# A change to a kernel

A Trainium2 kernel in raw Bass for eight cores. Each change is traced through the code before it is run; then its result is given, and at the end why.

## The inputs

The reference program's inputs, by name, type and shape, before any split over the cores:

~~~text
L0_attn_x: float32 [16, 2048, 1024]
L0_attn_W_r: float32 [1024, 1024]
L0_attn_W_k: float32 [1024, 1024]
L0_attn_W_v: float32 [1024, 1024]
L0_attn_W_w: float32 [1024, 1024]
L0_attn_W_o: float32 [1024, 1024]
L0_attn_u: float32 [16, 64]
L0_attn_tm_r: float32 [1024]
L0_attn_tm_k: float32 [1024]
L0_attn_tm_v: float32 [1024]
L0_attn_tm_w: float32 [1024]
L0_attn_ln_w: float32 [64]
L0_attn_ln_b: float32 [64]
L0_ffn_w_gate: float32 [4096, 1024]
L0_ffn_w_up: float32 [4096, 1024]
L0_ffn_w_down: float32 [1024, 4096]
~~~

## The kernel

This version passes the check below. Parts that the changes do not touch are left out, as marked.

~~~python
import contextlib
import numpy as np
import ml_dtypes
import concourse.bass as bass
import concourse.mybir as mybir
from concourse.bass_utils import run_bass_kernel_spmd
F32 = mybir.dt.float32
F16 = mybir.dt.float16
BF16 = mybir.dt.bfloat16
F8 = mybir.dt.float8e4
AF = mybir.ActivationFunctionType
ALU = mybir.AluOpType
AX = mybir.AxisListType
BQ, T, D, H, DH = 2, 2048, 1024, 16, 64
FF = 4096
NT = 16
SEQ = 8
NG = 32
EPS = 1e-5
RND = 1536.0
C4 = float(np.exp(1e-4))
MIXI = {"w": 0, "r": 1, "k": 2, "v": 3}
NCHUNK = 96
NSTG = 4
NNEG = 2
SUM_TILES = [14, 14, 14, 14, 14, 14, 12]
QNT_TILES = [12, 12, 12, 12, 12, 12, 12, 12]
Q0 = len(SUM_TILES)
LAG = 2
def build():
    nc = bass.Bass("TRN2", target_bir_lowering=False, dynamic_dma_scratch_size=2048)
    ext = lambda n, s, d=F32: nc.dram_tensor(n, s, d, kind="ExternalInput").ap()
    scr = lambda n, s, d: nc.dram_tensor(n, s, d, kind="Internal").ap()
    x_h = ext("x", [BQ * T, D])
    wf_h = {k: ext("w%st" % k, [D, D]) for k in "wrkvo"}
    wg_h, wu_h, wd_h = ext("wgt", [D, FF]), ext("wut", [D, FF]), ext("wdt", [FF, D])
    cf_h = ext("cf", [128, 306])
    cb_h = ext("cb", [128, 322], BF16)
    out_h = nc.dram_tensor("out", [BQ * T, D], F32, kind="ExternalOutput").ap()
    g8_h, u8_h, d8_h = scr("g8", [D, FF], F8), scr("u8", [D, FF], F8), scr("d8", [FF, D], F8)
    x1_h = scr("x1", [BQ * T, D], F32)
    es = contextlib.ExitStack()
    with es:
        def alloc(stack, name, shape, d):
            return stack.enter_context(nc.sbuf_tensor(name, shape, d))
        S = lambda name: es.enter_context(nc.semaphore(name))
        cf = alloc(es, "cf_s", [128, 306], F32)
        cb = alloc(es, "cb_s", [128, 322], BF16)
        wsc = alloc(es, "wsc", [128, 16], F32)
        acc = alloc(es, "acc", [128, NCHUNK], F32)
        ones, cmat, tm, up = cf[:, 0:128], cf[:, 128:258], cf[:, 258:290], cf[:, 290:298]
        lnw, lnb, eps_c, c4_c = [cf[:, 298 + i:299 + i] for i in range(4)]
        one_c = cf[:, 0:1]
        ident, bones = cb[:, 0:128], cb[:, 128:256]
        mstr, hsel = cb[:, 256:320], cb[:, 320:322]
        with contextlib.ExitStack() as ea:
            A = lambda n, s, d: alloc(ea, n, s, d)
            W = {k: A("W" + k, [128, 8, 1024], BF16) for k in "wrkvo"}
            xT = A("xT", [128, 8, 272], BF16)
            dx = A("dx", [128, 8, 256], BF16)
            mixb = [A("mix%d" % i, [128, 8, 256], BF16) for i in range(3)]
            lp = A("lp", [128, 2, 1024], F32)
            e1 = [A("e1_%d" % i, [128, 512], F32) for i in range(2)]
            e2 = [A("e2_%d" % i, [128, 8, 65], F32) for i in range(2)]
            ekb = [A("ek%d" % i, [128, 512], F32) for i in range(2)]
            xin = [A("xin%d" % i, [128, 1024], F32) for i in range(2)]
            xln = [A("xln%d" % i, [128, 1024], BF16) for i in range(2)]
            stg = [A("stg%d" % i, [128, 1024], F32) for i in range(NSTG)]
            neg = [A("neg%d" % i, [128, 1024], BF16) for i in range(NNEG)]
            q8 = [A("q8_%d" % i, [128, 1024], F8) for i in range(2)]
            rr = [A("rr%d" % i, [128, 8, 256], F32) for i in range(2)]
            rt = A("rt", [128, 8, 256], BF16)
            kt = A("kt", [128, 8, 256], BF16)
            re = [A("re%d" % i, [128, 2, 256], BF16) for i in range(2)]
            vv = A("vv", [128, 2, 1024], BF16)
            vb = A("vb", [128, 2, 1024], BF16)
            ktT = A("ktT", [128, 8, 2, 128], BF16)
            sf = [A("sf%d" % i, [128, 1024], BF16) for i in range(2)]
            st = [A("st%d" % i, [128, 512], BF16) for i in range(2)]
            st32 = A("st32", [128, 512], F32)
            osq = [A("osq%d" % i, [128, 512], BF16) for i in range(2)]
            rstd = A("rstd", [128, 512], F32)
            tt = A("tt", [128, 512], F32)
            on = A("on", [128, 8, 256], BF16)
            xr = [A("xres%d" % i, [128, 1024], F32) for i in range(2)]
            bS = A("bS", [128, 32], F32)
            hinv = A("hinv", [128, 32], F32)
            ftr = A("ftr", [128, 8, 4], F32)
            bst = A("bst", [128, 2, 12], F32)
            mv = A("mv", [128, 2, 2], F32)
            rsd = A("rsd", [128, 2], F32)
            nb = A("nb", [128, 2], F32)
            vsum = A("vsum", [128, 2, 16], F32)
        with contextlib.ExitStack() as eb:
            B = lambda n, s, d: alloc(eb, n, s, d)
            wg = B("wg_s", [128, 8, FF], F8)
            wu = B("wu_s", [128, 8, FF], F8)
            wd = B("wd_s", [128, 32, D], F8)
            x1 = [B("x1_%d" % i, [128, 1024], F32) for i in range(4)]
            hh = B("hh", [128, 1024], F32)
            hq = B("hq", [128, 1024], F16)
            hqb = B("hqb", [128, 1024], BF16)
            hqT = [B("hqT%d" % i, [128, 8, 128], BF16) for i in range(2)]
# ... lines 104 to 113 left out
            gu = [B("gu%d" % i, [128, FF], F32) for i in range(2)]
            gq = B("gq", [128, FF], F16)
            gqb = B("gqb", [128, FF], BF16)
            gqT = B("gqT", [128, 32, 128], BF16)
            sil = [B("sil%d" % i, [128, 512], F32) for i in range(2)]
        ps = es.enter_context(nc.psum_tensor("ps", [128, 4096], F32))
        def bank(b, k=1):
            return ps[:, b * 512:(b + k) * 512]
        q_c = [S("q_const%d" % i) for i in range(2)]
        q_W = {k: S("q_W" + k) for k in "wrko"}
        q_stg = [S("q_stg%d" % i) for i in range(NSTG)]
        q_xin = [S("q_xin%d" % i) for i in range(2)]
        q_T = [S("q_T%d" % i) for i in range(2)]
        q_ktT = [S("q_ktT%d" % i) for i in range(2)]
        q_xres = [S("q_xres%d" % i) for i in range(2)]
        q_x1st = [S("q_x1st%d" % i) for i in range(2)]
        q_q8 = [S("q_q8%d" % i) for i in range(2)]
        q_w8 = [S("q_w8%s" % i) for i in "gud"]
        q_x1 = [S("q_x1_%d" % i) for i in range(4)]
        q_out = [S("q_out%d" % i) for i in range(4)]
        s_lnr, s_xln, s_w, s_l, s_re, s_rr, s_E, s_ek, s_v, s_sq, s_rstd, s_abs = [
            S("s_" + k) for k in ("lnr", "xln", "w", "l", "re", "rr", "E", "ek", "v", "sq",
                                  "rstd", "abs")]
        v_lnst, v_nb, v_col, v_mix, v_kt, v_ak, v_b, v_st, v_mask, v_t1, v_on, v_x1 = [
            S("v_" + k) for k in ("lnst", "nb", "col", "mix", "kt", "ak", "b", "st", "mask",
                                  "t1", "on", "x1")]
        v_wv, v_abs, v_acc, v_thr, v_q8 = [S("v_" + k) for k in ("wv", "abs", "acc", "thr", "q8")]
        v_vb, g_neg = S("v_vb"), S("g_neg")
        p_w, p_r, p_args, p_k, p_b, p_v, p_o, p_sc, p_kv, p_far, p_av, p_var, p_wsum = [
            S("p_" + k) for k in ("w", "r", "args", "k", "b", "v", "o", "sc", "kv", "far",
                                  "av", "var", "wsum")]
        p_of = {"w": p_w, "r": p_r, "k": p_k, "v": p_v}
        (s_ln2, s_h, s_sil) = [S("s_" + k) for k in ("ln2", "h", "sil")]
        v_st2, v_nb2, v_gu, v_out = [S("v_" + k) for k in ("st2", "nb2", "gu", "out")]
        p_gate, p_up, p_dn = [S("p_" + k) for k in ("gate", "up", "dn")]
        v_gqb, v_hqb = S("v_gqb"), S("v_hqb")
        q_gT, q_hT = S("q_gT"), S("q_hT")
        def block(h, i):
            return h[(i // 4) * 128:(i // 4 + 1) * 128, (i % 4) * 1024:(i % 4 + 1) * 1024]
        def chunk_src(i):
            j, r = i // 32, i % 32
            return rows(wd_h, r) if j == 2 else block((wg_h, wu_h)[j], r)
        def chunk_dst(i):
            j, r = i // 32, i % 32
            return rows(d8_h, r) if j == 2 else block((g8_h, u8_h)[j], r)
        def rows(h, g):
            return h[g * 128:(g + 1) * 128, :]
        def mixbuf(kind, m):
            return mixb[(4 * m + MIXI[kind]) % 3]
        def wide(w):
            return w.rearrange("(k p) o -> p k o", p=128)
        def sum_range(n):
            a = sum(SUM_TILES[:max(n, 0)])
            return range(a, a + (SUM_TILES[n] if 0 <= n < Q0 else 0))
        def qnt_count(n):
            return QNT_TILES[n - Q0] if Q0 <= n < Q0 + len(QNT_TILES) else 0
        blk = es.enter_context(nc.Block())
        @blk.sync
        def _(sy):
            for i, (dst, src) in enumerate(((cf, cf_h), (cb, cb_h))):
                sy.dma_start(out=dst[:], in_=src).then_inc(q_c[i], 16)
            def load_x(m):
                for g in range(2):
                    if m >= 1:
                        sy.wait_ge(s_xln, 2 * (m - 1) + g + 1)
                    sy.dma_start(out=xin[g][:], in_=rows(x_h, 2 * m + g)).then_inc(q_xin[g], 16)
            def turn_x(m):
                sy.wait_ge(v_col, m + 1)
                for g in range(2):
                    sy.wait_ge(s_xln, 2 * m + g + 1)
                    sy.dma_start_transpose(out=xT[:, :, 16 + 128 * g:144 + 128 * g],
                                           in_=xln[g][:]).then_inc(q_T[g], 16)
            def turn_kt(m):
                for h in range(2):
                    sy.wait_ge(v_kt, 4 * m + 2 * h + 2)
                    if m >= 1:
                        sy.wait_ge(p_kv, 4 * m)
                    sy.dma_start_transpose(
                        out=ktT[:, 4 * h:4 * h + 4, :, :].rearrange("p a b c -> p (a b) c"),
                        in_=kt[:, 4 * h:4 * h + 4, :].rearrange("p a b -> p (a b)")
                        ).then_inc(q_ktT[h], 16)
            def load_xres(n):
                for g in range(2):
                    if n >= 1:
                        sy.wait_ge(q_x1st[g], 16 * n)
                    sy.dma_start(out=xr[g][:], in_=rows(x_h, 2 * n + g)).then_inc(q_xres[g], 16)
            def store_x1(n):
                for g in range(2):
                    sy.wait_ge(v_x1, 4 * n + 2 * g + 2)
                    sy.dma_start(out=rows(x1_h, 2 * n + g), in_=xr[g][:]).then_inc(q_x1st[g], 16)
# ... lines 204 to 218 left out
            for i in range(2):
                sy.wait_ge(q_x1st[i], 16 * NT)
                sy.wait_ge(q_q8[i], 16 * (NCHUNK // 2))
            sy.wait_ge(v_on, 4 * NT)
            sy.wait_ge(p_o, 4 * NT)
# ... lines 224 to 227 left out
            def tr_h(g):
                sy.wait_ge(v_hqb, g + 1)
                if g >= 2:
                    sy.wait_ge(p_up, 8 * (g - 1))
                sy.dma_start_transpose(out=hqT[g % 2][:], in_=hqb[:]).then_inc(q_hT, 16)
            def tr_g(g):
                sy.wait_ge(v_gqb, g + 1)
                if g >= 1:
                    sy.wait_ge(p_dn, g)
                sy.dma_start_transpose(out=gqT[:], in_=gqb[:]).then_inc(q_gT, 16)
# ... lines 238 to 254 left out
            sy.wait_ge(v_out, NG)
            sy.dma_start(out=rows(out_h, NG - 1), in_=x1[(NG - 1) % 4][:]
                         ).then_inc(q_out[(NG - 1) % 4], 16)
            for i in range(4):
                sy.wait_ge(q_out[i], 16 * (NG // 4))
        @blk.gpsimd
        def _(gp):
            def stage(j, src):
                gp.dma_start(out=stg[j % NSTG][:], in_=src).then_inc(q_stg[j % NSTG], 16)
            def staged(j):
                gp.wait_ge(q_stg[j % NSTG], 16 * (j // NSTG + 1))
            def sum_free(i):
                if i < 0:
                    gp.wait_ge(v_wv, 8 + i + 1)
                elif i % 2:
                    gp.wait_ge(v_abs, i // 2 + 1)
                else:
                    gp.wait_ge(s_abs, i // 2 + 1)
            def cut(i):
                staged(8 + NCHUNK + i)
                if i >= NNEG:
                    gp.wait_ge(v_q8, i - NNEG + 1)
                gp.tensor_scalar(neg[i % NNEG][:], stg[i % NSTG][:],
                                 wsc[:, 3 + i // 32:4 + i // 32], None, ALU.is_lt
                                 ).then_inc(g_neg, 1)
            def put(i):
                gp.wait_ge(v_q8, i + 1)
                gp.dma_start(out=chunk_dst(i), in_=q8[i % 2][:]).then_inc(q_q8[i % 2], 16)
                if i + NSTG < NCHUNK:
                    stage(8 + NCHUNK + i + NSTG, chunk_src(i + NSTG))
            gp.dma_start(out=W["w"][:], in_=wide(wf_h["w"])).then_inc(q_W["w"], 16)
            gp.dma_start(out=W["r"][:], in_=wide(wf_h["r"])).then_inc(q_W["r"], 16)
            for c in range(NSTG):
                stage(c, rows(wf_h["v"], c))
            gp.dma_start(out=W["k"][:], in_=wide(wf_h["k"])).then_inc(q_W["k"], 16)
            for c in range(NSTG, 8):
                gp.wait_ge(v_wv, c - NSTG + 1)
                stage(c, rows(wf_h["v"], c))
            gp.dma_start(out=W["o"][:], in_=wide(wf_h["o"])).then_inc(q_W["o"], 16)
            for n in range(NT):
                for i in sum_range(n):
                    sum_free(i - NSTG)
                    stage(8 + i, chunk_src(i))
                if n == Q0:
                    for i in range(NSTG):
                        sum_free(NCHUNK - NSTG + i)
                        stage(8 + NCHUNK + i, chunk_src(i))
                    gp.wait_ge(v_thr, 1)
                a = sum(QNT_TILES[:max(n - Q0, 0)])
                for i in range(a, a + qnt_count(n)):
                    cut(i)
                    if i >= LAG:
                        put(i - LAG)
                if n + 1 == Q0 + len(QNT_TILES):
                    for i in range(NCHUNK - LAG, NCHUNK):
                        put(i)
        @blk.scalar
        def _(sc):
            sums = [0]
            def sum_chunk(n):
                i = sums[0]
                if i in sum_range(n):
                    sc.wait_ge(q_stg[i % NSTG], 16 * ((8 + i) // NSTG + 1))
                    sc.activation(stg[i % NSTG][:], stg[i % NSTG][:], AF.Abs,
                                  accum_out=acc[:, i:i + 1]).then_inc(s_abs, 1)
                    sums[0] += 2
            def ln_rstd(m):
                sc.wait_ge(v_lnst, m + 1)
                sc.activation(rsd[:], mv[:, :, 1], AF.Ln, bias=eps_c)
                sc.drain()
                sc.activation(rsd[:], rsd[:], AF.Exp, scale=-0.5).then_inc(s_lnr, 1)
            def ln_apply(m):
                sc.wait_ge(v_nb, m + 1)
                for g in range(2):
                    if m >= 1:
                        sc.wait_ge(q_T[g], 16 * m)
                    sc.activation(xln[g][:], xin[g][:], AF.Identity, bias=nb[:, g:g + 1],
                                  scale=rsd[:, g:g + 1]).then_inc(s_xln, 1)
            def w_evac(m, u):
                g, hf = u // 2, u % 2
                sc.wait_ge(p_w, 4 * m + u + 1)
                if u == 0 and m >= 1:
                    sc.wait_ge(p_args, 8 * m)
                sc.activation(lp[:, g, hf * 512:(hf + 1) * 512], bank(u % 2), AF.Exp, scale=-1.0
                              ).then_inc(s_w, 1)
                if hf:
                    sc.drain()
                    sc.activation(lp[:, g, :], lp[:, g, :], AF.Ln, bias=c4_c, scale=C4
                                  ).then_inc(s_l, 1)
            def r_evac(m, u):
                sc.wait_ge(p_r, 4 * m + u + 1)
                if u == 0 and m >= 2:
                    sc.wait_ge(v_on, 4 * (m - 1))
                sc.activation(rr[m % 2][:, 2 * u:2 * u + 2, :].rearrange("p a b -> p (a b)"),
                              bank(u % 2), AF.Exp, scale=-1.0).then_inc(s_re, 1)
            def r_fin(m, h):
                r = rr[m % 2][:, 4 * h:4 * h + 4, :].rearrange("p a b -> p (a b)")
                sc.drain()
                sc.activation(r, r, AF.Ln, bias=one_c)
                sc.drain()
                sc.activation(r, r, AF.Exp, scale=-1.0).then_inc(s_rr, 1)
            def decay(m, rc):
                p = rc // 2
                sc.wait_ge(p_args, 8 * m + rc + 1)
                if rc % 2 == 0 and 4 * m + p >= 2:
                    sc.wait_ge(v_ak, 4 * m + p - 1)
                a = bank(2 + rc % 2)[:, 0:260].rearrange("p (c t) -> p c t", t=65)
                h = rc % 2
                sc.activation(e1[p % 2][:, h * 256:(h + 1) * 256].rearrange("p (c t) -> p c t", t=64),
                              a[:, :, 0:64], AF.Exp)
                sc.activation(e2[p % 2][:, 4 * h:4 * h + 4, :], a, AF.Exp, scale=-1.0
                              ).then_inc(s_E, 1)
            def ek(m, p):
                sc.wait_ge(p_k, 4 * m + p + 1)
                for h in range(2):
                    sc.activation(ekb[p % 2][:, h * 256:(h + 1) * 256],
                                  bank(4 + p % 2)[:, h * 256:(h + 1) * 256], AF.Exp,
                                  bias=up[:, 2 * p + h:2 * p + h + 1]).then_inc(s_ek, 1)
            def v_evac(m, u):
                g, hf = u // 2, u % 2
                sc.wait_ge(p_v, 4 * m + u + 1)
                if u == 0 and m >= 1:
                    sc.wait_ge(p_av, 4 * m)
                    sc.wait_ge(v_vb, 2 * m)
                sc.activation(vv[:, g, hf * 512:(hf + 1) * 512], bank(u % 2), AF.Copy
                              ).then_inc(s_v, 1)
            def square(n, c):
                sc.wait_ge(p_av, 4 * n + c + 1)
                if 4 * n + c >= 2:
                    sc.wait_ge(p_var, 4 * n + c - 1)
                sc.activation(osq[c % 2][:], bank(6 + c % 2), AF.Square).then_inc(s_sq, 1)
            def rs(n, c):
                k = 4 * n + c
                sc.wait_ge(p_var, k + 1)
                if k >= 1:
                    sc.wait_ge(v_t1, k)
                sc.activation(rstd[:], bank(5), AF.Ln, bias=eps_c, scale=1.0 / DH)
                sc.drain()
                sc.activation(rstd[:], rstd[:], AF.Exp, scale=-0.5).then_inc(s_rstd, 1)
            def unit(m, i):
                if m < NT:
                    if i < 4:
                        w_evac(m, i)
                    else:
                        r_evac(m, i - 4)
                    if i == 5:
                        r_fin(m, 0)
            def part_a(n):
                for c in range(4):
                    unit(n + 1, 2 * c)
                    if c >= 1:
                        rs(n, c - 1)
                    square(n, c)
                    unit(n + 1, 2 * c + 1)
                    if c < 3:
                        sum_chunk(n)
                rs(n, 3)
            def part_b(n):
                m = n + 1
                if m < NT:
                    for p in range(4):
                        decay(m, 2 * p)
                        decay(m, 2 * p + 1)
                        if p == 0:
                            r_fin(m, 1)
                        ek(m, p)
                        sum_chunk(n)
                    for u in range(4):
                        v_evac(m, u)
                    if m + 2 < NT:
                        ln_rstd(m + 2)
                        ln_apply(m + 2)
            for i in range(2):
                sc.wait_ge(q_c[i], 16)
            ln_rstd(0)
            ln_apply(0)
            for i in range(8):
                unit(0, i)
            ln_rstd(1)
            ln_apply(1)
            part_b(-1)
            for n in range(NT):
                part_a(n)
                part_b(n)
            def ln2(g):
                sc.wait_ge(v_st2, g + 1)
                sc.activation(rs2[:, 0:1], mv2[:, 1:2], AF.Ln, bias=eps_c)
                sc.drain()
                sc.activation(rs2[:, 1:2], rs2[:, 0:1], AF.Exp, scale=-0.5).then_inc(s_ln2, 1)
            def h_apply(g):
                sc.wait_ge(v_nb2, g + 1)
                sc.activation(hh[:], x1[g % 4][:], AF.Identity, bias=nb2[:, 0:1],
                              scale=rs2[:, 1:2]).then_inc(s_h, 1)
            def silu(g, fc):
                k = 8 * g + fc
                sc.wait_ge(p_gate, k + 1)
                if k >= 2:
                    sc.wait_ge(v_gu, k - 1)
                sc.activation(sil[fc % 2][:], bank(fc % 2), AF.Silu,
                              scale=dqg[:, g % 2:g % 2 + 1]).then_inc(s_sil, 1)
            for g in range(2):
                ln2(g)
# ... lines 457 to 459 left out
            for g in range(NG):
                for fc in range(8):
                    if g + 1 < NG:
                        silu(g + 1, fc)
                    if fc == 2 and g + 2 < NG:
                        ln2(g + 2)
                    if fc == 4 and g + 2 < NG:
                        h_apply(g + 2)
        @blk.vector
        def _(v):
            qn = [0, 0]
            sums = [1]
            def sum_chunk(n):
                i = sums[0]
                if i in sum_range(n):
                    v.wait_ge(q_stg[i % NSTG], 16 * ((8 + i) // NSTG + 1))
                    v.tensor_reduce(acc[:, i:i + 1], stg[i % NSTG][:], axis=AX.X, op=ALU.add,
                                    apply_absolute_value=True).then_inc(v_abs, 1)
                    sums[0] += 2
            def q_chunk(n, last=False):
                if not last:
                    sum_chunk(n)
                    if qn[1] >= qnt_count(n):
                        return
                    qn[1] += 1
                    if n == Q0 and qn[1] <= LAG:
                        return
                i = qn[0]
                v.wait_ge(g_neg, i + 1)
                if i >= 2:
                    v.wait_ge(q_q8[i % 2], 16 * (i // 2))
                v.scalar_tensor_tensor(q8[i % 2][:], stg[i % NSTG][:], wsc[:, i // 32:i // 32 + 1],
                                       neg[i % NNEG][:], ALU.is_gt, ALU.subtract, saturate=False
                                       ).then_inc(v_q8, 1)
                qn[0] += 1
            def center_v():
                for c in range(8):
                    v.wait_ge(q_stg[c % NSTG], 16 * (c // NSTG + 1))
                    w3 = stg[c % NSTG][:].rearrange("p (h j) -> p h j", j=64)
                    v.reduce_sum(vsum[:, c % 2, :], w3, axis=AX.X)
                    v.drain()
                    v.scalar_tensor_tensor(W["v"][:, c, :].rearrange("p (h j) -> p h j", j=64),
                                           vsum[:, c % 2, :].unsqueeze(2).broadcast_to((128, 16, 64)),
                                           -1.0 / 64, w3, ALU.mult, ALU.add).then_inc(v_wv, 1)
            def w_total():
                v.wait_ge(s_abs, NCHUNK // 2)
                v.drain()
                v.reduce_sum(wsc[:, 12:15], acc[:].rearrange("p (j c) -> p j c", j=3), axis=AX.X
                             ).then_inc(v_acc, 1)
            def w_scales():
                v.wait_ge(p_wsum, 1)
                v.tensor_scalar(wsc[:, 9:12], ps[:, 7 * 512:7 * 512 + 3], 1.0 / (FF * D), 1e-5,
                                ALU.mult, ALU.max)
                v.drain()
                v.tensor_scalar(wsc[:, 0:3], wsc[:, 9:12], 0.5, None, ALU.mult)
                v.tensor_scalar(wsc[:, 3:6], wsc[:, 9:12], -0.5, None, ALU.mult)
                v.tensor_scalar(wsc[:, 6:9], wsc[:, 9:12], 1.0 / 127.0, None, ALU.mult)
                v.drain()
                v.engine_nop().then_inc(v_thr, 1)
            def ln_stats(m):
                for g in range(2):
                    v.wait_ge(q_xin[g], 16 * (m + 1))
                    for hf in range(2):
                        v.bn_stats(bst[:, g, 6 * hf:6 * hf + 6], xin[g][:, 512 * hf:512 * (hf + 1)])
                v.drain()
                v.bn_aggr(mv[:, 0, :], bst[:, 0, :])
                v.bn_aggr(mv[:, 1, :], bst[:, 1, :])
                v.drain()
                v.engine_nop().then_inc(v_lnst, 1)
            def ln_nb(m):
                v.wait_ge(s_lnr, m + 1)
                if m >= 1:
                    v.wait_ge(s_xln, 2 * m)
                v.scalar_tensor_tensor(nb[:], mv[:, :, 0], -1.0, rsd[:], ALU.mult, ALU.mult
                                       ).then_inc(v_nb, 1)
            def column(m):
                if m % SEQ == 0:
                    v.memset(xT[:, :, 15:16], 0.0).then_inc(v_col, 1)
                else:
                    v.tensor_copy(xT[:, :, 15:16], xT[:, :, 271:272]).then_inc(v_col, 1)
            def delta(m):
                for g in range(2):
                    v.wait_ge(q_T[g], 16 * (m + 1))
                v.tensor_sub(dx[:], xT[:, :, 16:272], xT[:, :, 15:271])
                v.drain()
            def mix(kind, m, a, b):
                i = MIXI[kind]
                if 4 * m + i >= 3 and a == 0:
                    pk, pn = "wrkv"[(4 * m + i - 3) % 4], (4 * m + i - 3) // 4
                    v.wait_ge(p_of[pk], 4 * (pn + 1))
                dst = mixbuf(kind, m)
                for dc in range(a, b):
                    v.scalar_tensor_tensor(dst[:, dc, :], dx[:, dc, :],
                                           tm[:, i * 8 + dc:i * 8 + dc + 1],
                                           xT[:, dc, 15:271], ALU.mult, ALU.add
                                           ).then_inc(v_mix, 1)
# ... lines 556 to 576 left out
            def factors():
                h3 = hinv[:].rearrange("p (a b) -> p a b", b=4)
                v.drain()
                v.tensor_mul(ftr[:, :, 1:4], h3[:, :, 0:3], h3[:, :, 1:4])
                v.tensor_copy(ftr[:, :, 0:1], h3[:, :, 0:1])
                v.drain()
            def b_copy(m):
                v.wait_ge(p_b, 4 * m + 4)
                if m >= 1:
                    v.wait_ge(v_vb, 2 * m)
                v.tensor_copy(bS[:], bank(6)[:, 0:32]).then_inc(v_b, 1)
            def times_b(m):
                v.wait_ge(v_b, m + 1)
                if m >= 1:
                    v.wait_ge(p_av, 4 * m)
                for g in range(2):
                    v.wait_ge(s_v, 4 * m + 2 * g + 2)
                    v.tensor_tensor(
                        vb[:, g, :].rearrange("p (h j) -> p h j", j=64),
                        vv[:, g, :].rearrange("p (h j) -> p h j", j=64),
                        bS[:, 16 * g:16 * g + 16].unsqueeze(2).broadcast_to((128, 16, 64)),
                        ALU.mult).then_inc(v_vb, 1)
            def by_head(t):
                return t.rearrange("p (a b) -> p a b", a=8)
# ... lines 601 to 619 left out
            def mask(n, g):
                v.wait_ge(p_sc, 2 * n + g + 1)
                if n >= 1:
                    v.wait_ge(p_av, 4 * (n - 1) + 2 * g + 2)
                v.tensor_mul(sf[g][:].rearrange("p (h t) -> p h t", t=64),
                             bank(2, 2).rearrange("p (h t) -> p h t", t=64),
                             mstr.unsqueeze(1).broadcast_to((128, 16, 64))).then_inc(v_mask, 1)
            def norm1(n, c):
                v.wait_ge(s_rstd, 4 * n + c + 1)
                if 4 * n + c >= 1:
                    v.wait_ge(v_on, 4 * n + c)
                v.scalar_tensor_tensor(tt[:], bank(6 + c % 2), lnw, rstd[:], ALU.mult, ALU.mult
                                       ).then_inc(v_t1, 1)
            def norm2(n, c):
                if c == 0 and n >= 1:
                    v.wait_ge(p_o, 4 * n)
                v.wait_ge(v_t1, 4 * n + c + 1)
                v.scalar_tensor_tensor(on[:, :, c * 64:(c + 1) * 64], by_head(tt[:]), lnb,
                                       rr[n % 2][:, :, c * 64:(c + 1) * 64], ALU.add, ALU.mult
                                       ).then_inc(v_on, 1)
            def o_add(n, u):
                g, hf = u // 2, u % 2
                v.wait_ge(p_o, 4 * n + u + 1)
                if hf == 0:
                    v.wait_ge(q_xres[g], 16 * (n + 1))
                cols = slice(hf * 512, (hf + 1) * 512)
                v.tensor_add(xr[g][:, cols], xr[g][:, cols], bank(u % 2)).then_inc(v_x1, 1)
            def part_a(n):
                m = n + 1
                if n == Q0:
                    w_total()
                state(n, 0)
                mask(n, 0)
                for c in range(4):
# ... lines 654 to 658 left out
                    kind, a = "kkvv"[c], 4 * (c % 2)
                    if m < NT:
                        mix(kind, m, a, a + 2)
                    if c >= 1:
                        norm2(n, c - 1)
                    if m < NT:
                        mix(kind, m, a + 2, a + 4)
                    if n == Q0 and c == 0:
                        w_scales()
                    q_chunk(n)
                if m + 1 < NT:
                    v.drain()
                    column(m + 1)
            def part_b(n):
                m = n + 1
                if m < NT:
                    ak_pair(m, 0)
                if n >= 0:
                    norm1(n, 3)
                    norm2(n, 3)
                if m < NT:
                    q_chunk(n)
                    for p in range(1, 4):
                        ak_pair(m, p)
                        q_chunk(n)
                    factors()
                    b_copy(m)
                    if m + 2 < NT:
                        ln_stats(m + 2)
                    q_chunk(n)
                    if m + 1 < NT:
                        delta(m + 1)
                        mix("w", m + 1, 0, 8)
                    if m + 2 < NT:
                        ln_nb(m + 2)
                if n >= 0:
                    for u in range(4):
                        o_add(n, u)
                        if m + 1 < NT:
                            mix("r", m + 1, 2 * u, 2 * u + 2)
                        if u < 3:
                            q_chunk(n)
                elif m + 1 < NT:
                    mix("r", m + 1, 0, 8)
                if m < NT:
                    times_b(m)
                if n + 1 == Q0 + len(QNT_TILES):
                    for i in range(LAG):
                        q_chunk(n, True)
                qn[1] = 0
            for i in range(2):
                v.wait_ge(q_c[i], 16)
            ln_stats(0)
            ln_nb(0)
            column(0)
            delta(0)
            mix("w", 0, 0, 8)
# ... lines 716 to 727 left out
            def stats2(g):
                v.wait_ge(q_x1[g % 4], 16 * (g // 4 + 1))
                v.bn_stats(bst2[:, 0:6], x1[g % 4][:, 0:512])
                v.bn_stats(bst2[:, 6:12], x1[g % 4][:, 512:1024])
                v.drain()
                v.bn_aggr(mv2[:], bst2[:]).then_inc(v_st2, 1)
            def nbias2(g):
                v.wait_ge(s_ln2, g + 1)
                v.scalar_tensor_tensor(nb2[:, 0:1], mv2[:, 0:1], -1.0, rs2[:, 1:2], ALU.mult,
                                       ALU.mult).then_inc(v_nb2, 1)
            def h_quant(g):
                i = g % 2
# ... lines 740 to 753 left out
                v.drain()
                v.tensor_scalar(hqb[:], hq[:], -RND, None, ALU.add).then_inc(v_hqb, 1)
            def prod(g, fc):
                k = 8 * g + fc
                v.wait_ge(p_up, k + 1)
                v.wait_ge(s_sil, k + 1)
                dst = gu[g % 2][:, fc * 512:(fc + 1) * 512]
                v.scalar_tensor_tensor(dst, bank(2 + fc % 2), dqu[:, g % 2:g % 2 + 1],
                                       sil[fc % 2][:], ALU.mult, ALU.mult).then_inc(v_gu, 1)
                v.drain()
                v.reduce_max(gmx[:, fc:fc + 1], dst, axis=AX.X, apply_absolute_value=True)
            def g_quant(g):
# ... lines 766 to 781 left out
                v.drain()
                v.tensor_scalar(gqb[:], gq[:], -RND, None, ALU.add).then_inc(v_gqb, 1)
            def final(g):
                v.wait_ge(p_dn, g + 1)
                v.scalar_tensor_tensor(x1[g % 4][:], bank(4, 2), dqd[:, g % 2:g % 2 + 1],
                                       x1[g % 4][:], ALU.mult, ALU.add).then_inc(v_out, 1)
            for g in range(2):
                stats2(g)
# ... lines 790 to 808 left out
        def _(t):
# ... lines 810 to 846 left out
            def unit(m, i):
                if m < NT:
                    if i < 4:
                        w_unit(m, i)
                    else:
                        r_unit(m, i - 4)
            def args(m, rc):
                if rc == 0:
                    t.wait_ge(s_l, 2 * (m + 1))
                if rc >= 2:
                    t.wait_ge(s_E, 8 * m + rc - 1)
                elif m >= 1:
                    t.wait_ge(v_mask, 2 * m)
                for g in range(2):
                    i = t.matmul(bank(2 + rc % 2)[:, g * 130:(g + 1) * 130],
                                 lp[:, g, rc * 128:(rc + 1) * 128], cmat, start=True, stop=True)
                i.then_inc(p_args, 1)
# ... lines 864 to 884 left out
            def b_pair(m, p):
                t.wait_ge(v_ak, 4 * m + p + 1)
                if p == 0 and m >= 1:
                    t.wait_ge(v_t1, 4 * (m - 1) + 3)
                for h in range(2):
                    for g in range(2):
                        c = 16 * g + 2 * (2 * p + h)
                        i = t.matmul(bank(6)[:, c:c + 2], re[p % 2][:, h, g * 128:(g + 1) * 128],
                                     hsel, start=True, stop=True)
                i.then_inc(p_b, 1)
# ... lines 895 to 927 left out
            def part(b, rb, h):
                return ps[rb:rb + 64, b * 512 + h * 64:b * 512 + (h + 1) * 64]
# ... lines 930 to 958 left out
            def av(n, c):
                g, rb = c // 2, 64 * (c % 2)
                tok = slice(c * 64, (c + 1) * 64)
                t.wait_ge(v_mask, 2 * n + g + 1)
                t.wait_ge(v_vb, 2 * n + g + 1)
                if c == 0:
                    t.wait_ge(v_b, n + 1)
# ... lines 966 to 969 left out
                if n == Q0 and c == 1:
                    t.wait_ge(v_thr, 1)
                far = 64 - rb
                def carried(hp, rc):
                    return t.matmul(part(6 + c % 2, hp, rc),
                                    st[c % 2][hp:hp + 64, rc * 64:rc * 64 + 64],
                                    rt[hp:hp + 64, rc, tok], start=(rc == 0), stop=False,
                                    tile_position=(hp, hp))
                def within(hp, rc):
                    h = slice((2 * rc + hp // 64) * 64, (2 * rc + hp // 64 + 1) * 64)
                    t.matmul(part(6 + c % 2, hp, rc), vv[rb:rb + 64, g, h],
                             sf[g][rb:rb + 64, hp * 8 + rc * 64:hp * 8 + rc * 64 + 64],
                             start=False, stop=False, tile_position=(rb, hp))
                    return t.matmul(part(6 + c % 2, hp, rc), vb[rb:rb + 64, g, h],
                                    ident[rb:rb + 64, rb:rb + 64], start=False, stop=(rc == 7),
                                    tile_position=(rb, hp))
                for rc in range(8):
# ... lines 987 to 990 left out
                    within(rb, rc)
                t.wait_ge(p_far, 4 * n + c + 1)
                for rc in range(8):
                    i = within(far, rc)
                i.then_inc(p_av, 1)
            def var(n, c):
                t.wait_ge(s_sq, 4 * n + c + 1)
                if c >= 1:
                    t.wait_ge(s_rstd, 4 * n + c)
                t.matmul(bank(5), bones, osq[c % 2][:], start=True, stop=True).then_inc(p_var, 1)
            def w_sums():
                t.wait_ge(v_acc, 1)
                t.wait_ge(v_t1, 4 * Q0)
                t.matmul(ps[:, 7 * 512:7 * 512 + 3], ones, wsc[:, 12:15], start=True, stop=True
                         ).then_inc(p_wsum, 1)
            def part_a(n):
                front(n, 0)
                for c in range(4):
                    kv(n, c)
                    if n == Q0 and c == 0:
                        w_sums()
                    unit(n + 1, 2 * c)
# ... lines 1013 to 1019 left out
            def part_b(n):
                m = n + 1
                if m < NT:
                    args(m, 0)
                    args(m, 1)
                    for p in range(4):
                        k_pair(m, p)
                        if p < 3:
                            args(m, 2 * p + 2)
                            args(m, 2 * p + 3)
                        if p >= 1:
                            b_pair(m, p - 1)
                    v_unit(m, 0)
                    b_pair(m, 3)
                    for u in range(1, 4):
                        v_unit(m, u)
                if n >= 0:
                    for u in range(4):
                        o_unit(n, u)
# ... lines 1039 to 1044 left out
            def gate_up(g, fc):
                k = 8 * g + fc
                if fc == 0:
                    t.wait_ge(q_hT, 16 * (g + 1))
                if k >= 2:
                    t.wait_ge(v_gu, k - 1)
                for b, w, done in ((fc % 2, wg, p_gate), (2 + fc % 2, wu, p_up)):
                    for kc in range(8):
                        i = t.matmul(bank(b), hqT[g % 2][:, kc, :],
                                     w[:, kc, fc * 512:(fc + 1) * 512],
                                     start=(kc == 0), stop=(kc == 7))
                    i.then_inc(done, 1)
            def down(g):
                t.wait_ge(q_gT, 16 * (g + 1))
                if g >= 1:
                    t.wait_ge(v_out, g)
                for hf in range(2):
                    for kc in range(32):
                        i = t.matmul(bank(4 + hf), gqT[:, kc, :],
                                     wd[:, kc, hf * 512:(hf + 1) * 512],
                                     start=(kc == 0), stop=(kc == 31))
                i.then_inc(p_dn, 1)
# ... lines 1067 to 1072 left out
            for g in range(NG):
# ... lines 1074 to 1076 left out
                down(g)
    return nc
def _prep_inputs(ip):
    f = lambda k: np.asarray(ip[k], np.float32)
    x = f("L0_attn_x")
    cf = np.zeros((128, 306), np.float32)
    cf[:, 0:128] = 1.0
    s = np.arange(128)[:, None]
    for j in range(2):
        t = np.arange(65)[None, :]
        cf[:, 128 + 65 * j:193 + 65 * j] = (s // 64 == j) * np.where(s % 64 >= t, 0.5, -0.5)
    for m, k in enumerate(["tm_w", "tm_r", "tm_k", "tm_v"]):
        cf[:, 258 + 8 * m:266 + 8 * m] = f("L0_attn_" + k).reshape(8, 128).T
    cf[:, 290:298] = f("L0_attn_u").reshape(8, 128).T
    cf[:, 298] = np.tile(f("L0_attn_ln_w"), 2)
    cf[:, 299] = np.tile(f("L0_attn_ln_b"), 2)
    cf[:, 300], cf[:, 301] = EPS, C4
    cb = np.zeros((128, 322), np.float32)
    cb[:, 0:128] = np.eye(128)
    cb[:, 128:256] = s // 64 == np.arange(128)[None, :] // 64
    cb[:, 256:320] = np.arange(64)[None, :] > s % 64
    cb[:, 320:322] = s // 64 == np.arange(2)[None, :]
    tr = lambda k: np.ascontiguousarray(f(k).T)
    base = {
        "wwt": tr("L0_attn_W_w"), "wrt": tr("L0_attn_W_r"), "wkt": tr("L0_attn_W_k"),
        "wvt": tr("L0_attn_W_v"), "wot": tr("L0_attn_W_o"),
        "wgt": tr("L0_ffn_w_gate"), "wut": tr("L0_ffn_w_up"), "wdt": tr("L0_ffn_w_down"),
        "cf": cf, "cb": cb.astype(ml_dtypes.bfloat16),
    }
    return [dict(base, x=np.ascontiguousarray(x[2 * c:2 * c + 2]).reshape(BQ * T, D))
            for c in range(8)]
def kernel(**inputs):
    in_maps = _prep_inputs(inputs)
    nc = build()
    res = run_bass_kernel_spmd(nc, in_maps, core_ids=list(range(8)))
    return np.concatenate([r["out"].reshape(BQ, T, D) for r in res.results], axis=0
                          ).astype(np.float32)
~~~

## The check

Each version is built for the chip and then run in the instruction-level simulator with its race detector on. The run must end, and the outputs must be finite and agree with the reference within bounds. A version can fail by a data race, a semaphore race, a deadlock, NaN or inf, wrong values, a read of memory that it has not written, or a refusal by the build. The simulator fills memory that was never written with NaN and refuses most reads of bytes that still belong to an earlier tile. The race detector takes semaphore waits and drains, with what follows from them, as order. Queue order serves between TensorE's matmuls and transposes, except in the row-tile case below; on another engine it does not order a compute instruction's write after an earlier compute instruction's read, whatever the distance. It also counts as data races, when nothing orders them, two engines on one PSUM bank and 32-partition quadrant, reads included; two matmuls from different row tiles of one tiling mode into one bank and quadrant; and two Pool instructions in which different Q7 cores both read or both write the same 16 partitions, the cores being counted from each operand's start partition. A wait on an engine's compute instruction covers its earlier compute instructions. Most reads of SBUF or PSUM bytes last written under another tensor's name are refused, padding included.

## Change 1, to the kernel above

~~~diff
--- before.py
+++ after.py
@@ -22,11 +22,12 @@
 MIXI = {"w": 0, "r": 1, "k": 2, "v": 3}
 NCHUNK = 96
 NSTG = 4
-NNEG = 2
+NRND = 3
 SUM_TILES = [14, 14, 14, 14, 14, 14, 12]
 QNT_TILES = [12, 12, 12, 12, 12, 12, 12, 12]
 Q0 = len(SUM_TILES)
 LAG = 2
+DLAG = 1
 def build():
     nc = bass.Bass("TRN2", target_bir_lowering=False, dynamic_dma_scratch_size=2048)
     ext = lambda n, s, d=F32: nc.dram_tensor(n, s, d, kind="ExternalInput").ap()
@@ -47,10 +48,9 @@
         cf = alloc(es, "cf_s", [128, 306], F32)
         cb = alloc(es, "cb_s", [128, 322], BF16)
         wsc = alloc(es, "wsc", [128, 16], F32)
-        acc = alloc(es, "acc", [128, NCHUNK], F32)
         ones, cmat, tm, up = cf[:, 0:128], cf[:, 128:258], cf[:, 258:290], cf[:, 290:298]
         lnw, lnb, eps_c, c4_c = [cf[:, 298 + i:299 + i] for i in range(4)]
-        one_c = cf[:, 0:1]
+        one_c, rnd_c, neg_c = cf[:, 0:1], cf[:, 302:303], cf[:, 303:304]
         ident, bones = cb[:, 0:128], cb[:, 128:256]
         mstr, hsel = cb[:, 256:320], cb[:, 320:322]
         with contextlib.ExitStack() as ea:
@@ -66,7 +66,7 @@
             xin = [A("xin%d" % i, [128, 1024], F32) for i in range(2)]
             xln = [A("xln%d" % i, [128, 1024], BF16) for i in range(2)]
             stg = [A("stg%d" % i, [128, 1024], F32) for i in range(NSTG)]
-            neg = [A("neg%d" % i, [128, 1024], BF16) for i in range(NNEG)]
+            rw = [A("rw%d" % i, [128, 1024], F16) for i in range(NRND)]
             q8 = [A("q8_%d" % i, [128, 1024], F8) for i in range(2)]
             rr = [A("rr%d" % i, [128, 8, 256], F32) for i in range(2)]
             rt = A("rt", [128, 8, 256], BF16)
@@ -78,7 +78,7 @@
             sf = [A("sf%d" % i, [128, 1024], BF16) for i in range(2)]
             st = [A("st%d" % i, [128, 512], BF16) for i in range(2)]
             st32 = A("st32", [128, 512], F32)
-            osq = [A("osq%d" % i, [128, 512], BF16) for i in range(2)]
+            osq = A("osq", [128, 512], BF16)
             rstd = A("rstd", [128, 512], F32)
             tt = A("tt", [128, 512], F32)
             on = A("on", [128, 8, 256], BF16)
@@ -90,7 +90,8 @@
             mv = A("mv", [128, 2, 2], F32)
             rsd = A("rsd", [128, 2], F32)
             nb = A("nb", [128, 2], F32)
-            vsum = A("vsum", [128, 2, 16], F32)
+            acc = q8[0][:].bitcast(F32)
+            vsum = q8[1][:].bitcast(F32)[:, 0:32].rearrange("p (a h) -> p a h", a=2)
         with contextlib.ExitStack() as eb:
             B = lambda n, s, d: alloc(eb, n, s, d)
             wg = B("wg_s", [128, 8, FF], F8)
@@ -138,7 +139,7 @@
             S("v_" + k) for k in ("lnst", "nb", "col", "mix", "kt", "ak", "b", "st", "mask",
                                   "t1", "on", "x1")]
         v_wv, v_abs, v_acc, v_thr, v_q8 = [S("v_" + k) for k in ("wv", "abs", "acc", "thr", "q8")]
-        v_vb, g_neg = S("v_vb"), S("g_neg")
+        v_vb, v_rw, s_rw, s_q8 = [S(k) for k in ("v_vb", "v_rw", "s_rw", "s_q8")]
         p_w, p_r, p_args, p_k, p_b, p_v, p_o, p_sc, p_kv, p_far, p_av, p_var, p_wsum = [
             S("p_" + k) for k in ("w", "r", "args", "k", "b", "v", "o", "sc", "kv", "far",
                                   "av", "var", "wsum")]
@@ -261,8 +262,6 @@
         def _(gp):
             def stage(j, src):
                 gp.dma_start(out=stg[j % NSTG][:], in_=src).then_inc(q_stg[j % NSTG], 16)
-            def staged(j):
-                gp.wait_ge(q_stg[j % NSTG], 16 * (j // NSTG + 1))
             def sum_free(i):
                 if i < 0:
                     gp.wait_ge(v_wv, 8 + i + 1)
@@ -270,18 +269,13 @@
                     gp.wait_ge(v_abs, i // 2 + 1)
                 else:
                     gp.wait_ge(s_abs, i // 2 + 1)
-            def cut(i):
-                staged(8 + NCHUNK + i)
-                if i >= NNEG:
-                    gp.wait_ge(v_q8, i - NNEG + 1)
-                gp.tensor_scalar(neg[i % NNEG][:], stg[i % NSTG][:],
-                                 wsc[:, 3 + i // 32:4 + i // 32], None, ALU.is_lt
-                                 ).then_inc(g_neg, 1)
+            def refill(i):
+                if i + NSTG < NCHUNK:
+                    gp.wait_ge(s_rw, i + 1)
+                    stage(8 + NCHUNK + i + NSTG, chunk_src(i + NSTG))
             def put(i):
-                gp.wait_ge(v_q8, i + 1)
+                gp.wait_ge(s_q8, i + 1)
                 gp.dma_start(out=chunk_dst(i), in_=q8[i % 2][:]).then_inc(q_q8[i % 2], 16)
-                if i + NSTG < NCHUNK:
-                    stage(8 + NCHUNK + i + NSTG, chunk_src(i + NSTG))
             gp.dma_start(out=W["w"][:], in_=wide(wf_h["w"])).then_inc(q_W["w"], 16)
             gp.dma_start(out=W["r"][:], in_=wide(wf_h["r"])).then_inc(q_W["r"], 16)
             for c in range(NSTG):
@@ -299,10 +293,9 @@
                     for i in range(NSTG):
                         sum_free(NCHUNK - NSTG + i)
                         stage(8 + NCHUNK + i, chunk_src(i))
-                    gp.wait_ge(v_thr, 1)
                 a = sum(QNT_TILES[:max(n - Q0, 0)])
                 for i in range(a, a + qnt_count(n)):
-                    cut(i)
+                    refill(i)
                     if i >= LAG:
                         put(i - LAG)
                 if n + 1 == Q0 + len(QNT_TILES):
@@ -310,7 +303,7 @@
                         put(i)
         @blk.scalar
         def _(sc):
-            sums = [0]
+            sums, qn = [0], [0, 0]
             def sum_chunk(n):
                 i = sums[0]
                 if i in sum_range(n):
@@ -318,6 +311,28 @@
                     sc.activation(stg[i % NSTG][:], stg[i % NSTG][:], AF.Abs,
                                   accum_out=acc[:, i:i + 1]).then_inc(s_abs, 1)
                     sums[0] += 2
+            def q_chunk(n):
+                if qn[1] >= qnt_count(n):
+                    return
+                i = qn[0]
+                if i == 0:
+                    sc.wait_ge(v_thr, 1)
+                sc.wait_ge(q_stg[i % NSTG], 16 * ((8 + NCHUNK + i) // NSTG + 1))
+                if i >= NRND:
+                    sc.wait_ge(s_q8, i - NRND + 1)
+                sc.activation(rw[i % NRND][:], stg[i % NSTG][:], AF.Identity, bias=rnd_c,
+                              scale=wsc[:, i // 32:i // 32 + 1]).then_inc(s_rw, 1)
+                if i >= LAG:
+                    q_put(i - LAG)
+                qn[0] += 1
+                qn[1] += 1
+            def q_put(i):
+                sc.wait_ge(v_rw, i + 1)
+                if i >= 2:
+                    sc.wait_ge(q_q8[i % 2], 16 * (i // 2))
+                sc.activation(q8[i % 2][:], rw[i % NRND][:], AF.Identity, bias=neg_c,
+                              saturate=False
+                              ).then_inc(s_q8, 1)
             def ln_rstd(m):
                 sc.wait_ge(v_lnst, m + 1)
                 sc.activation(rsd[:], mv[:, :, 1], AF.Ln, bias=eps_c)
@@ -380,9 +395,9 @@
                               ).then_inc(s_v, 1)
             def square(n, c):
                 sc.wait_ge(p_av, 4 * n + c + 1)
-                if 4 * n + c >= 2:
-                    sc.wait_ge(p_var, 4 * n + c - 1)
-                sc.activation(osq[c % 2][:], bank(6 + c % 2), AF.Square).then_inc(s_sq, 1)
+                if 4 * n + c >= 1:
+                    sc.wait_ge(p_var, 4 * n + c)
+                sc.activation(osq[:], bank(6 + c % 2), AF.Square).then_inc(s_sq, 1)
             def rs(n, c):
                 k = 4 * n + c
                 sc.wait_ge(p_var, k + 1)
@@ -408,6 +423,8 @@
                     unit(n + 1, 2 * c + 1)
                     if c < 3:
                         sum_chunk(n)
+                    if c >= 1:
+                        q_chunk(n)
                 rs(n, 3)
             def part_b(n):
                 m = n + 1
@@ -419,11 +436,20 @@
                             r_fin(m, 1)
                         ek(m, p)
                         sum_chunk(n)
+                        q_chunk(n)
                     for u in range(4):
                         v_evac(m, u)
+                        if u == 1:
+                            q_chunk(n)
                     if m + 2 < NT:
                         ln_rstd(m + 2)
                         ln_apply(m + 2)
+                    for i in range(4):
+                        q_chunk(n)
+                if n + 1 == Q0 + len(QNT_TILES):
+                    for i in range(NCHUNK - LAG, NCHUNK):
+                        q_put(i)
+                qn[1] = 0
             for i in range(2):
                 sc.wait_ge(q_c[i], 16)
             ln_rstd(0)
@@ -482,15 +508,12 @@
                     if qn[1] >= qnt_count(n):
                         return
                     qn[1] += 1
-                    if n == Q0 and qn[1] <= LAG:
+                    if n == Q0 and qn[1] <= DLAG:
                         return
                 i = qn[0]
-                v.wait_ge(g_neg, i + 1)
-                if i >= 2:
-                    v.wait_ge(q_q8[i % 2], 16 * (i // 2))
-                v.scalar_tensor_tensor(q8[i % 2][:], stg[i % NSTG][:], wsc[:, i // 32:i // 32 + 1],
-                                       neg[i % NNEG][:], ALU.is_gt, ALU.subtract, saturate=False
-                                       ).then_inc(v_q8, 1)
+                v.wait_ge(s_rw, i + 1)
+                v.tensor_scalar(rw[i % NRND][:], rw[i % NRND][:], RND - 1.0, RND + 1.0, ALU.max,
+                                ALU.min).then_inc(v_rw, 1)
                 qn[0] += 1
             def center_v():
                 for c in range(8):
@@ -504,15 +527,14 @@
             def w_total():
                 v.wait_ge(s_abs, NCHUNK // 2)
                 v.drain()
-                v.reduce_sum(wsc[:, 12:15], acc[:].rearrange("p (j c) -> p j c", j=3), axis=AX.X
+                v.reduce_sum(wsc[:, 12:15], acc[:, 0:NCHUNK].rearrange("p (j c) -> p j c", j=3), axis=AX.X
                              ).then_inc(v_acc, 1)
             def w_scales():
                 v.wait_ge(p_wsum, 1)
                 v.tensor_scalar(wsc[:, 9:12], ps[:, 7 * 512:7 * 512 + 3], 1.0 / (FF * D), 1e-5,
                                 ALU.mult, ALU.max)
                 v.drain()
-                v.tensor_scalar(wsc[:, 0:3], wsc[:, 9:12], 0.5, None, ALU.mult)
-                v.tensor_scalar(wsc[:, 3:6], wsc[:, 9:12], -0.5, None, ALU.mult)
+                v.reciprocal(wsc[:, 0:3], wsc[:, 9:12])
                 v.tensor_scalar(wsc[:, 6:9], wsc[:, 9:12], 1.0 / 127.0, None, ALU.mult)
                 v.drain()
                 v.engine_nop().then_inc(v_thr, 1)
@@ -665,7 +687,8 @@
                         mix(kind, m, a + 2, a + 4)
                     if n == Q0 and c == 0:
                         w_scales()
-                    q_chunk(n)
+                    if c >= 1:
+                        q_chunk(n)
                 if m + 1 < NT:
                     v.drain()
                     column(m + 1)
@@ -689,6 +712,7 @@
                     if m + 1 < NT:
                         delta(m + 1)
                         mix("w", m + 1, 0, 8)
+                    q_chunk(n)
                     if m + 2 < NT:
                         ln_nb(m + 2)
                 if n >= 0:
@@ -703,7 +727,7 @@
                 if m < NT:
                     times_b(m)
                 if n + 1 == Q0 + len(QNT_TILES):
-                    for i in range(LAG):
+                    for i in range(DLAG):
                         q_chunk(n, True)
                 qn[1] = 0
             for i in range(2):
@@ -997,7 +1021,7 @@
                 t.wait_ge(s_sq, 4 * n + c + 1)
                 if c >= 1:
                     t.wait_ge(s_rstd, 4 * n + c)
-                t.matmul(bank(5), bones, osq[c % 2][:], start=True, stop=True).then_inc(p_var, 1)
+                t.matmul(bank(5), bones, osq[:], start=True, stop=True).then_inc(p_var, 1)
             def w_sums():
                 t.wait_ge(v_acc, 1)
                 t.wait_ge(v_t1, 4 * Q0)
@@ -1090,7 +1114,7 @@
     cf[:, 290:298] = f("L0_attn_u").reshape(8, 128).T
     cf[:, 298] = np.tile(f("L0_attn_ln_w"), 2)
     cf[:, 299] = np.tile(f("L0_attn_ln_b"), 2)
-    cf[:, 300], cf[:, 301] = EPS, C4
+    cf[:, 300], cf[:, 301], cf[:, 302], cf[:, 303] = EPS, C4, RND, -RND
     cb = np.zeros((128, 322), np.float32)
     cb[:, 0:128] = np.eye(128)
     cb[:, 128:256] = s // 64 == np.arange(128)[None, :] // 64
~~~

### Trace

1. The hunks, in order.
 - Constants: `NNEG` goes; `NRND = 3` and `DLAG = 1` come.
 - Tensors: `acc` and `vsum` become fp32 views of `q8[0]` and `q8[1]`; `neg` (2 BF16) becomes `rw` (3 F16); `osq` goes from two buffers to one; `rnd_c`, `neg_c` are cf columns 302 and 303.
 - Semaphores: `g_neg` goes; `v_rw`, `s_rw`, `s_q8` come.
 - Pool: `cut` becomes `refill`; `put` waits `s_q8`; the `v_thr` wait goes.
 - Scalar: new `q_chunk` and `q_put`, 12 call sites, a tail; `square` waits for one variance earlier.
 - Vector: `q_chunk` clamps `rw`; one call leaves part_a at c=0, one joins part_b before `ln_nb`; `wsc[:, 0:3]` becomes a reciprocal, `wsc[:, 3:6]` is no longer written.
 - TensorE reads `osq[:]`; the host fills the two cf columns.

2. Space, in bytes per partition. The five W take 81920; xT 4352, dx 4096, mix 12288, lp 8192, e1 4096, e2 4160, ek 4096, xin 8192, xln 4096, stg 16384: 151872. neg 4096, q8 2048, rr 16384, rt 4096, kt 4096, re 2048, vv, vb, ktT and sf 16384, st 2048, st32 2048, osq 2048: 207168. rstd 2048, tt 2048, on 4096, xr 8192: 223552. The small ones add 640, giving 224192, and the outer four 2316: 226508. The change is +6144 −4096 −1024 −384 −128 = +512, so 227020. 224 KiB less the 2048 scratch that the kernel asks for is 227328. It fits by at most 308, and rounding each small tensor up to 32 bytes costs about 116.

3. Are the aliased bytes safe? `q8[0]` is 1024 bytes, so `acc` is 256 floats and 96 are used; `vsum` uses 128 bytes of `q8[1]`. Each is a view of its own `q8` tensor, so no other name writes the bytes in phase A. All 96 columns are written (scalar even, vector odd) before `w_total`, which has `v.wait_ge(s_abs, NCHUNK // 2)` and a drain. The first `q8[0]` write is `q_put(0)`. Scalar passed `sc.wait_ge(v_thr, 1)` at i=0, and `v_thr` follows `p_wsum`, which follows `v_acc`. That chain covers the `acc` read, and `vsum`, whose last use in `center_v` lies much earlier on vector before the same drains.

4. Staging slots. Chunk i uses stage number 104+i, and 104 is a multiple of 4, so the slot is i%4. Scalar waits `16 * ((8 + NCHUNK + i) // NSTG + 1)`: i=0 waits 432, i=4 waits 448, i=95 waits 800 on slot 3 (numbers 3..199, 50 loads). `refill(i)` reloads the slot only after `s_rw >= i + 1`, and scalar is then the only reader. The first four loads sit behind `sum_free(92..95)`.

5. The `rw` ring. Scalar writes `rw[i % 3]` after `s_q8 >= i - 2`, thus after `q_put(i-3)` completed. That one waited `v_rw >= i - 2`, so vector's in-place clamp there is done too. i=3: waits 1, and `q_put(0)` was issued within call 2. i=95: waits 93, and `q_put(92)` came in call 94. Vector's clamp waits `s_rw >= i + 1`. No same-engine reuse is left to queue order.

6. The `q8` ring. `q_put(i)` waits `q_q8[i % 2] >= 16 * (i // 2)`: i=2 waits 16 on slot 0, i=95 waits 752 on slot 1. Each slot has one DMA in flight, since `put(i)` follows `s_q8 >= i + 1`. The Pool order is refill(i), put(i-2); scalar call i raises `s_rw` first and then issues `q_put(i-2)`, so Pool never needs a later scalar call. The total is 48 per slot, which sync's phase-end wait expects; that wait also implies all `rw` and `stg` reads are over before phase B.

7. Call counts. Scalar: part_a 3, the p loop 4, u==1 one, the tail 4: 12 per tile. Eight tiles (n=7..14) give 96, then `q_put(94)` and `q_put(95)` at n=14. Vector: part_a 3, part_b 1+3+1+1+3 = 9: 12. At n=7 the first call returns, so 11, then 7×12 = 84, then one last call: 96. At n=14, m=15 is still below NT, so no call is lost.

8. Can scalar and vector wait on each other? Scalar call j needs vector call j−1 (clamp K+j−2); vector call j needs scalar call j−1. Scalar places: c1, c2, c3, ek0..ek3, after v_evac 1, then four after `ln_apply`. Vector places: c1, c2, c3, after `norm2(n,3)`, ak1..ak3, after `ln_stats`, before `ln_nb`, o_add 0..2.
 - Call 4 on scalar needs vector 3, behind `ak_pair(m,0)` and `norm1(n,3)`; ek0 and `rs(n,3)` come earlier on scalar.
 - Scalar 7 needs vector 6, behind ak3, whose decay and ek inputs were issued before scalar 6. The body of `ak_pair` is left out.
 - The tight spot: `ln_apply(m+2)` needs `v_nb`, raised by `ln_nb` after vector call 8. That needs scalar call 7, which stands before `ln_rstd`. It closes.
 - Scalar 8 then needs vector 7, and 9 needs vector 8, both before `ln_nb`; scalar 10 and 11 need o_add 0 and 1, whose banks the v_evacs freed earlier. Bodies of `o_unit` and part of tensor's part_a are not printed.
 - Across tiles, scalar 0 needs the previous vector 11, which needs the previous scalar 10.

9. Did moving vector's sums starve a stage? Scalar sum a needs vector sum a−3; vector sum a needs scalar a−2. With vector's seven now at c1..ak3 and scalar's at c0..p3, scalar 3 (after ek0) needs vector 0 (c1), and the next tile's 0 needs vector 4. Seven fit in 12 calls, and all finish in tile 6, so `w_total` at n=7 is met.

10. Single `osq`. `square(n,c)` waits `p_var >= 4n+c`; `rs(n,c-1)`, or `rs(n-1,3)` for c=0, already waited the same value earlier on scalar. No new cycle arises, and the TensorE read is over before the rewrite.

11. Values. w/s + 1536 in F16 has spacing 1 between 1024 and 2048, so the store rounds to an integer. The clamp gives 1535..1537, and subtracting 1536 leaves −1, 0, 1, exact in fp8. Scalar computes in fp32 with one fused multiply-add, as the Trainium skill states on its ScalarE page, so only weights within about 1e-4 of ±0.5 could flip. The reciprocal reads `wsc[:, 9:12]` after a drain, and `wsc[:, 6:9]` is unchanged. Columns 302 and 303 are within 306 and filled.

12. Operands. Scalar writes SBUF with [128,1] scale and bias; vector's F16 clamp has immediates. Whether `activation` accepts `saturate=False`, and how the fp32 `bitcast` view is treated, the Trainium skill does not say; nothing printed refuses either.

13. Weighing. No fault was found. The riskiest new access is the scalar write of `q8[0]` over `acc`, closed by `sc.wait_ge(v_thr, 1)`; the riskiest wait is vector's extra call before `ln_nb`, closed by scalar's call at `u == 1`. The forecast is a pass, with doubt left on the builder's view of the new operands and on unprinted bodies.

Verdict before the run: it passes the check (chance of passing: 85 in 100).

### Result

The version passed the check.

## Why change 1 passed

A near version deadlocked:

~~~text
DeadlockException: Deadlock detected!
simulate(): machine quiescent with 5 timeline(s) still parked — deadlock:
  Core 0: DVE waits for ACT, ACT waits for DVE.
  Core 0: DVE is stuck at I-6384 (EventSemaphore, just before kernel.py:550): s_lnr (Sem133) is 10 and must be >= 11. ACT I-2550 (Activation, kernel.py:339) would add 1, but comes 22 instructions after I-2528, where ACT is stuck; 5 more instructions would add to it.
  Core 0: ACT is stuck at I-2528 (EventSemaphore, just before kernel.py:332): v_rw (Sem163) is 7 and must be >= 8. DVE I-6394 (TensorScalarPtr, kernel.py:510) would add 1, but comes 10 instructions after I-6384, where DVE is stuck; 88 more instructions would add to it.
[cut]
~~~

From that version to this one:

~~~diff
--- before.py
+++ after.py
@@ -28,4 +28,5 @@
 Q0 = len(SUM_TILES)
 LAG = 2
+DLAG = 1
 def build():
     nc = bass.Bass("TRN2", target_bir_lowering=False, dynamic_dma_scratch_size=2048)
@@ -423,5 +424,6 @@
                     if c < 3:
                         sum_chunk(n)
-                    q_chunk(n)
+                    if c >= 1:
+                        q_chunk(n)
                 rs(n, 3)
             def part_b(n):
@@ -438,8 +440,11 @@
                     for u in range(4):
                         v_evac(m, u)
-                        q_chunk(n)
+                        if u == 1:
+                            q_chunk(n)
                     if m + 2 < NT:
                         ln_rstd(m + 2)
                         ln_apply(m + 2)
+                    for i in range(4):
+                        q_chunk(n)
                 if n + 1 == Q0 + len(QNT_TILES):
                     for i in range(NCHUNK - LAG, NCHUNK):
@@ -504,5 +509,5 @@
                         return
                     qn[1] += 1
-                    if n == Q0 and qn[1] <= LAG:
+                    if n == Q0 and qn[1] <= DLAG:
                         return
                 i = qn[0]
@@ -683,5 +688,6 @@
                     if n == Q0 and c == 0:
                         w_scales()
-                    q_chunk(n)
+                    if c >= 1:
+                        q_chunk(n)
                 if m + 1 < NT:
                     v.drain()
@@ -707,4 +713,5 @@
                         delta(m + 1)
                         mix("w", m + 1, 0, 8)
+                    q_chunk(n)
                     if m + 2 < NT:
                         ln_nb(m + 2)
@@ -721,5 +728,5 @@
                     times_b(m)
                 if n + 1 == Q0 + len(QNT_TILES):
-                    for i in range(LAG):
+                    for i in range(DLAG):
                         q_chunk(n, True)
                 qn[1] = 0
~~~

The place that could most easily have broken is the crossing of two waits in tiles 7 to 12: vector's `ln_nb` waits `s_lnr`, which scalar raises in `ln_rstd`, while scalar's `q_put(i - LAG)` waits `v_rw`, which vector raises.

In the near version scalar made all four `v_evac` calls of `q_chunk` before `ln_rstd`, 12 calls per tile (0 to 11). Vector's clamp was two calls behind, so vector's nine calls before `ln_nb` at n=7 gave only clamps 0 to 6. Scalar's call 9 ran `q_put(7)` and waited `v_rw` >= 8 with 7 there; vector waited `s_lnr` >= 11 (m+2 = 10) with 10 there. That is the message's pair.

Here `if u == 1:` leaves eight scalar calls (0 to 7) before `ln_rstd`; the other four come after `ln_apply`. Call 7 ends in `q_put(5)` and needs `v_rw` >= 6. Vector has nine calls before `ln_nb` and `DLAG = 1`, so at n=7 clamps 0 to 7 precede it, bringing `v_rw` to 8. The last needs `s_rw` >= 8, which scalar's call 7 raises before its `q_put`.

The rule comes from the code and the message: an engine's wait holds everything queued behind it.

On a chip. No chip run of this version is shown, and a pass in the simulator leaves that open.

The trace in hindsight. The forecast was right. Step 8 decided it: vector's call before `ln_nb` needs scalar call 7, which stands before `ln_rstd`, and scalar 8 and 9 need vector 7 and 8.

Step 1 is false in two places: "12 call sites" should be four printed sites making 12 calls per tile, and "`square` waits for one variance earlier" should be one later, since the wait rises from `4 * n + c - 1` to `4 * n + c`.

The pass settles step 12's doubts for the builder and simulator: `saturate=False` on `activation` and the `bitcast` views were accepted. It also settles that the layout counted in step 2 fits, though not the exact margin. Step 8 rested partly on the left-out bodies of `ak_pair` and `o_unit` and part of tensor's `part_a`.

To carry over. When work is handed back and forth between two in-order engines, count each side's calls before every other mutual wait, here `ln_rstd` and `ln_nb`, and check that no call before one needs a partner's call after the other.
